# A change to a kernel

A Trainium2 kernel in raw Bass. Each change is traced through the code before it is run; then its result is given, and at the end why.

## The inputs

From the reference program:

~~~python
kernel_name = 'mk_xattn_ffn_d1_seqx_r2_37bf70'
~~~

The reference program's inputs, by name, type and shape:

~~~text
x: float32 [4, 1024, 1024]
ctx_2048: float32 [4, 1024, 1024]
L0_ffn_gate_w: float32 [1024, 32]
L0_ffn_w_gate: float32 [32, 1024, 704]
L0_ffn_w_up: float32 [32, 1024, 704]
L0_ffn_w_down: float32 [32, 704, 1024]
L0_ffn_sw_gate: float32 [1024, 1408]
L0_ffn_sw_up: float32 [1024, 1408]
L0_ffn_sw_down: float32 [1408, 1024]
~~~

## The kernel

This version passes the check below. Parts that the changes do not touch are left out, as marked.

~~~python
from contextlib import ExitStack
import concourse.bass as bass
from concourse import mybir
F32 = mybir.dt.float32
F16 = mybir.dt.float16
I32 = mybir.dt.int32
U32 = mybir.dt.uint32
ALU = mybir.AluOpType
ACT = mybir.ActivationFunctionType
AX = mybir.AxisListType
ds = bass.ds
P = 128
B, S, H = 4, 1024, 1024
E, TOPK, GROUPS, TOPG = 32, 6, 4, 2
M = 704
KH = H // P
KM = -(-M // P)
M_LAST = M - (KM - 1) * P
T = B * S
TT = T // P
BT = S // P
# ... lines 22 to 29 left out
GU = KH * 2 * M
WCOLS = GU + KM * H
CHUNKS = KH + KM
# ... lines 33 to 42 left out
class Chain:
    def __init__(self, engine, sem, base):
        self.engine, self.sem, self.base, self.n = engine, sem, base, 0
    def __call__(self, instruction):
        mark(self, instruction)
        wait_last(self)
def mark(step, instruction):
    step.n += 1
    instruction.then_inc(step.sem, 1)
def wait_last(step):
    if step.n:
        step.engine.wait_ge(step.sem, step.base + step.n)
def build(nc, x, ctx_in, gate_w, w_gate, w_up, w_down, sw_gate, sw_up, sw_down, out):
# ... lines 56 to 63 left out
    with ExitStack() as stack:
        def sb(name, shape, dt):
            return stack.enter_context(nc.sbuf_tensor(name, shape, dt))
        def psum(name, shape, dt):
            return stack.enter_context(nc.psum_tensor(name, shape, dt))
        def sem(name):
            return stack.enter_context(nc.semaphore(name))
        wts = sb("wts", [P, 2, 2, WCOLS], F16)
        stage = sb("stage", [P, STAGES, 2 * M], F32)
        xin = sb("xin", [P, 2, H], F16)
        xT_pair = sb("xT", [P, 2, 2 * KH, P], F16)
        xT = xT_pair[:, 0, :, :].rearrange("p (a k) n -> p a k n", a=2)
        sil = sb("sil", [P, 2, CH], F32)
        hid = sb("hid", [P, 2, CH], F32)
        hid_hl = sb("hid_hl", [P, 2 * M], F16)
# ... lines 79 to 84 stand in the diff
        gw_f = sb("gw_f", [P, KH * E], F32)
        gw = sb("gw", [P, 2, KH * E], F16)
        iota_e = sb("iota_e", [P, E], F32)
        iota_p = sb("iota_p", [P, 1], F32)
        iota_t = sb("iota_t", [P, SLOT_TILES], F32)
        amax_p, amax, safe, to_q, from_q = (sb(n, [P, 2, KH], F32) for n in (
            "amax_p", "amax", "safe", "to_q", "from_q"))
        stats_q, mv_q, stats_l, mv_l = (sb(n, [P, w], F32) for n, w in (
            ("stats_q", 12), ("mv_q", 2), ("stats_l", 12), ("mv_l", 2)))
        var_q, std_q, scale_q, shift_q = (sb(n, [P, 1], F32) for n in ("var_q", "std_q", "scale_q", "shift_q"))
        var_l, std_l, scale_l, shift_l = (sb(n, [P, 1], F32) for n in ("var_l", "std_l", "scale_l", "shift_l"))
        group8, group_top, expert_top = (sb(n, [P, 8], F32) for n in ("group8", "group_top", "expert_top"))
        group_idx, expert_idx = sb("group_idx", [P, 8], U32), sb("expert_idx", [P, 8], U32)
        group_f = sb("group_f", [P, TOPG], F32)
# ... lines 99 to 121 left out
        n_ct = 2 * KH * S
        cT = [area[:, 0:n_ct].rearrange("p (a k n) -> p a k n", a=2, k=KH) for area in (at_start, early)]
        xqT = xin[:, :, :].rearrange("p a (k n) -> p a k n", k=KH)
# ... lines 125 to 128 left out
        qin, quant, rnd, deq = ([area_rows(area, i).bitcast(F32) for area in (early, at_start)] for i in range(4))
# ... lines 130 to 135 left out
                     for ap in (early[:, 0:n_hot // 2], early[:, n_hot:2 * n_hot].bitcast(F32)))
        mask, pre_a, pre_b = (early[:, 2 * n_hot + TT * E * i:2 * n_hot + TT * E * (i + 1)]
                              .rearrange("p (t e) -> p t e", t=TT) for i in range(3))
        place = early[:, 2 * n_hot + TT * E * 3:2 * n_hot + TT * E * 5].bitcast(F32).rearrange("p (t e) -> p t e", t=TT)
        tab_cmp = early[0:1, 6 * H:6 * H + 2 * SLOT_TILES * E].bitcast(F32).rearrange("p (t e) -> p t e", t=SLOT_TILES)
        xsc = [early[:, 2 * H * i:2 * H * (i + 1)] for i in range(2)]
        zeros = early[:, 4 * H:6 * H]
        late = wts[:, 0, :, :].rearrange("p a c -> p (a c)").bitcast(F32)
        gat = [late[:, u * TOPK * H:(u + 1) * TOPK * H].rearrange("p (k d) -> p k d", k=TOPK) for u in range(2)]
        total = [late[:, (2 * TOPK + u) * H:(2 * TOPK + u + 1) * H] for u in range(2)]
        a_rows = [late[:, (2 * TOPK + 2 + u) * H:(2 * TOPK + 3 + u) * H] for u in range(2)]
        ps_t = psum("ps_t", [P, 2, H], F16)
        ps_gu = psum("ps_gu", [P, 4, 512], F32)
        ps_gu_flat = ps_gu[:, :, :].rearrange("p a n -> p (a n)")
# ... lines 150 to 155 stand in the diff
        conv_step, conv_done, weights_ready = (sem(n) for n in ("conv_step", "conv_done", "weights_ready"))
# ... lines 157 to 162 stand in the diff
            "var_q_ready", "std_q_ready", "scale_q_ready", "norm_q"))
        var_l_ready, std_l_ready, scale_l_ready, norm_l = (sem(n) for n in (
            "var_l_ready", "std_l_ready", "scale_l_ready", "norm_l"))
        x1_free, x2_high, x2_ready = (sem(n) for n in ("x1_free", "x2_high", "x2_ready"))
        tr_done, tr_free, attn_done, logits_done, logits_free, x1_out, x2_out = (sem(n) for n in (
            "tr_done", "tr_free", "attn_done", "logits_done", "logits_free", "x1_out", "x2_out"))
        ctx_step, mean_step, scale_step, x_step, ln_step, top_step = (sem(n) for n in (
            "ctx_step", "mean_step", "scale_step", "x_step", "ln_step", "top_step"))
        route_step, top_ready, sig_ready, mask_ready, rank_done, rank_used, slots_ready, tables_ready, pad_out = (
            sem(n) for n in ("route_step", "top_ready", "sig_ready", "mask_ready", "rank_done", "rank_used",
                             "slots_ready", "tables_ready", "pad_out"))
        xt_out = sem("xt_out")
        xin_in, xt_in, gu_done, silu_done = (sem(n) for n in ("xin_in", "xt_in", "gu_done", "silu_done"))
        hid_done, hid_high, hid_low, ht_in, down_done, d_free, d_out = (sem(n) for n in (
            "hid_done", "hid_high", "hid_low", "ht_in", "down_done", "d_free", "d_out"))
        act_turn, dve_turn, pool_turn = (sem(n) for n in ("act_turn", "dve_turn", "pool_turn"))
        comb_step, comb_done, o_out = (sem(n) for n in ("comb_step", "comb_done", "o_out"))
        zeros_ready, zeros_out = sem("zeros_ready"), sem("zeros_out")
        stage_in = [sem(f"stage_in{i}") for i in range(STAGES)]
        xsc_in = [sem(f"xsc_in{u}") for u in range(2)]
# ... lines 183 to 189 stand in the diff
        X_SETS = 2 * TT
        N_ALL = TT + FULL
        N_MAX = TT + SLOT_TILES
        assert TT % 2 == 0 and N_ALL % 2 == 0 and N_MAX % 2 == 0
        CTX_STEPS, MEAN_STEPS, X_STEPS, LN_STEPS, TOP_STEPS, COMB_STEPS = 5, 2, 6, 3, 10, 6
        def stage_of(o, c):
            return (o * CHUNKS + c) % STAGES
        def loads_of(o, c):
            return sum((g % STAGES) == stage_of(o, c) for g in range(o * CHUNKS + c + 1))
        def set_of_x(i):
            return i if isinstance(i, int) and i < 2 else i * 2 - 2
        def set_of_x2(i):
            return X_SETS - TT + i if isinstance(i, int) and i >= TT - 2 else i * 2 + 3
        pair_loads = [sum(g % STAGES == st for g in range(2 * CHUNKS)) for st in range(STAGES)]
        block = stack.enter_context(nc.Block())
        @block.sync
        def _(sp):
            def load_piece(o, c, gate, up, down):
                st = stage_of(o, c)
                if c < KH:
                    sp.dma_start(stage[:, st, 0:M], gate[c * P:(c + 1) * P, :]).then_inc(stage_in[st], 16)
                    sp.dma_start(stage[:, st, M:2 * M], up[c * P:(c + 1) * P, :]).then_inc(stage_in[st], 16)
                else:
                    r0 = (c - KH) * P
# ... lines 214 to 221 left out
            sp.dma_start(gw_f[:, :].rearrange("p (k e) -> p k e", k=KH),
                         gate_w.rearrange("(k p) e -> p k e", p=P)).then_inc(gw_in, 16)
            def load_q(kind, i):
                sp.wait_ge(qin_free[kind], i + 1)
                sp.dma_start(qin[kind], (x_rows, c_rows)[kind][ds(i * P, P), :]).then_inc(qin_in[kind], 16)
# ... lines 227 to 233 left out
                sp.wait_ge(x2_ready, i + 2)
                sp.dma_start(rows_x[ds(i * P, P), :], x2nat.rearrange("p a d -> p (a d)")).then_inc(x2_out, 16)
            def store_xt(i):
                sp.wait_ge(tr_free, set_of_x2(i) + 2)
                sp.dma_start(cols_x[ds(i * P, P), :], xT_pair[:, 0, :, :].rearrange("p k n -> p (k n)")).then_inc(xt_out, 16)
            load_q(CTX, 0)
            load_q(X, 0)
            load_res(0)
            with sp.Fori(1, BT + 1) as c:
                load_q(CTX, c)
            for c in range(STAGES):
                load_piece(0, c, *half_a)
            load_q(X, 1)
            load_q(X, 2)
# ... lines 248 to 275 stand in the diff
            store_xt(TT - 1)
            for c in range(STAGES + CLEAD - 1, CHUNKS):
                sp.wait_ge(conv_done, c - STAGES + 1)
                load_piece(0, c, *half_a)
            sp.wait_ge(slots_ready, 1)
            for u in range(2):
                sp.dma_start(xsc[u], rows_x[u * P:(u + 1) * P, :]).then_inc(xsc_in[u], 16)
            def zero_tile(t):
                sp.dma_start(rows_d[ds((N_ALL + t) * P, P), :], zeros.bitcast(F32)).then_inc(zeros_out, 16)
            assert EXTRA - 1 == 2 * (TT // 2 - 1)
            sp.wait_ge(zeros_ready, 1)
            with sp.Fori(1, TT // 2) as q:
                for u in range(2):
                    sp.wait_ge(scat_out[u], q * (16 * TOPK))
# ... lines 290 to 293 left out
            with sp.Fori(0, E // 2) as q:
# ... lines 295 to 313 left out
            side(1, 1)
            with sp.Fori(0, TT // 2 - 1) as q:
                for u in range(2):
                    store_out(q * 2 + u, u)
                    sp.wait_ge(o_out, q * 32 + 16 * (u + 1))
                    side(q * 2 + u + 2, u)
            store_out(TT - 2, 0)
            store_out(TT - 1, 1)
            sp.wait_ge(o_out, 16 * TT)
        @block.gpsimd
        def _(pool):
            g = nc.gpsimd
            g.memset(ident[:, :], 0.0).then_inc(pool_step, 1)
            g.memset(upper[:, :], 1.0).then_inc(pool_step, 1)
# ... lines 328 to 334 stand in the diff
                            pattern=[[1, P]], channel_multiplier=-1).then_inc(const_ready, 1)
            g.iota(iota_e[:, :], pattern=[[1, E]], base=0, channel_multiplier=0,
                   allow_small_or_imprecise_dtypes=True).then_inc(const_ready, 1)
            g.iota(iota_p[:, :], pattern=[[0, 1]], base=0, channel_multiplier=1,
                   allow_small_or_imprecise_dtypes=True).then_inc(const_ready, 1)
            g.iota(iota_t[:, :], pattern=[[1, SLOT_TILES]], base=0, channel_multiplier=0,
                   allow_small_or_imprecise_dtypes=True).then_inc(const_ready, 1)
            g.iota(row_n[:, :], pattern=[[1, LATE_ROWS]], base=N_ALL, channel_multiplier=0,
                   allow_small_or_imprecise_dtypes=True).then_inc(const_ready, 1)
            g.memset(amax[:, :, :], 0.0).then_inc(const_ready, 1)
            for kind in (X, CTX):
                pool.sem_inc(deq_ready[kind], 1)
            pool.sem_inc(x2_ready, 1)
            def split_piece(o, c, buf, pair=0):
                st = stage_of(o, c)
                cols, at = (2 * M, c * 2 * M) if c < KH else (H, GU + (c - KH) * H)
                high, low = wts[:, buf, 0, at:at + cols], wts[:, buf, 1, at:at + cols]
                raw = stage[:, st, 0:cols]
                step = pair * (4 * CHUNKS) + 2 * (o * CHUNKS + c)
                pool.wait_ge(stage_in[st], pair * (32 * pair_loads[st]) + 32 * loads_of(o, c))
                pool.sem_inc(pool_turn, 1)
                g.tensor_scalar(high, raw, WSCALE, 1.0, ALU.mult, ALU.mult).then_inc(conv_step, 1)
# ... lines 357 to 367 stand in the diff
                pool.wait_ge(unrounded[kind], i + 1)
                g.tensor_tensor(deq[kind].rearrange("p (k n) -> p k n", k=KH),
                                quant[kind].rearrange("p (k n) -> p k n", k=KH),
                                from_q[:, kind, :].unsqueeze(2).to_broadcast([P, KH, P]),
                                ALU.mult).then_inc(deq_ready[kind], 1)
            def low_of_nat(kind, i):
                pool.wait_ge(nat_high[kind], i + 1)
                g.tensor_tensor(nat[kind][:, 1, :], deq[kind], nat[kind][:, 0, :], ALU.subtract)\
                    .then_inc(nat_ready[kind], 1)
# ... lines 377 to 410 stand in the diff
                    pool.wait_ge(attn_done, TT - BT)
                    pool.wait_ge(ctr_done, TT + 1)
                split_piece(0, i - (TT - CLEAD + 1), 0)
            for c in range(CLEAD - 1, CHUNKS):
                split_piece(0, c, 0)
            pool.wait_ge(conv_done, CHUNKS)
# ... lines 417 to 427 stand in the diff
                        out=rows_x, out_offset=bass.IndirectOffsetOnAxis(ap=pad_now[:, u:u + 1], axis=0),
                        in_=zeros, in_offset=None, bounds_check=last_row, oob_is_err=False).then_inc(pad_out, 16)
            pad_four(0)
            with pool.Fori(1, E // 4) as q:
                pool.wait_ge(pad_out, q * 64)
                pad_four(q)
            with pool.Fori(0, TT // 2) as q:
                for u in range(2):
# ... lines 436 to 442 stand in the diff
                            out=rows_x, out_offset=bass.IndirectOffsetOnAxis(ap=slot_now[:, u, k:k + 1], axis=0),
                            in_=xsc[u], in_offset=None, bounds_check=last_row,
                            oob_is_err=False).then_inc(scat_out[u], 16)
            pool.wait_ge(zeros_out, 16 * (EXTRA + 1))
            pool.wait_ge(tables_ready, 1)
            pool.wait_ge(pad_out, 16 * E)
            for u in range(2):
                pool.wait_ge(scat_out[u], 16 * TOPK * TT // 2)
            with pool.Fori(0, E // 2) as q:
                for u in range(2):
                    done = pool.value_load(done_tab[0:1, ds(q * 2 + u, 1)], min_val=1, max_val=N_MAX)
                    pool.wait_ge(down_done, done)
                    pool.sem_inc(pool_turn, 1)
                    for c in range(CHUNKS):
                        split_piece(1 + u, c, 1 - u, q)
                    pool.wait_ge(conv_done, q * (2 * CHUNKS) + (2 + u) * CHUNKS)
                    pool.sem_inc(weights_ready, 1)
            done = pool.value_load(done_tab[0:1, E:E + 1], min_val=1, max_val=N_MAX)
            pool.wait_ge(down_done, done)
            pool.sem_inc(pool_turn, 1)
            for c in range(CHUNKS):
                split_piece(1, c, 1, E // 2)
            pool.wait_ge(conv_done, (E + 2) * CHUNKS)
            pool.sem_inc(weights_ready, 1)
            n_tiles = pool.value_load(count_tab[0:1, 0:1], min_val=N_ALL, max_val=N_MAX)
            pool.wait_ge(down_done, n_tiles)
            pool.wait_ge(d_out, n_tiles * 16 + 16)
            pool.sem_inc(pool_turn, 1)
            def gather(i, u, step):
                g.tensor_copy(slot_now[:, u, :], slot[:, ds(i, 1), :].rearrange("p a k -> p (a k)")
                              ).then_inc(pool_step, 1)
                pool.wait_ge(pool_step, step)
                pool.sem_inc(pool_turn, 1)
                for k in range(TOPK):
                    g.indirect_dma_start(
# ... lines 478 to 484 stand in the diff
                for u in range(2):
                    pool.wait_ge(comb_done, q * 2 + (u - 1))
                    gather(q * 2 + u, u, q * 2 + (u + 1 + step0))
        @block.tensor
        def _(pe):
            def transposes(src, to=ps_t):
                for a in range(2):
                    for k in range(KH):
                        last = nc.tensor.transpose(to[:, a, k * P:(k + 1) * P], src[:, a, k * P:(k + 1) * P],
                                                   ident[:, :])
                return last
            def three(dst, high, low, w_high, w_low, first, last):
                n = len(dst)
                for a, (left, right) in enumerate(((high, w_high), (high, w_low), (low, w_high))):
                    for c in range(n):
                        ins = nc.tensor.matmul(dst[c], left, right[c], start=(first and a == 0),
                                               stop=(last and a == 2))
                return ins
            pe.wait_ge(const_ready, CONSTS)
            pe.wait_ge(gw_ready, 1)
            pe.sem_inc(ctr_done, 1)
            def tr(src, t, ready, n):
                pe.wait_ge(ready, n)
                pe.wait_ge(tr_free, t + 1)
                transposes(src).then_inc(tr_done, 1)
            def tr_ctx(c):
# ... lines 511 to 516 stand in the diff
                tr(x2nat, set_of_x2(i), x2_ready, i + 2)
            def attend(i, b, x2_too=True):
                pe.wait_ge(tr_free, set_of_x(i) + 2)
                pe.wait_ge(ctr_free, (b + 1) * BT + 1)
                pe.wait_ge(x1_free, i + 1)
                for k in range(KH):
                    if x2_too and k == 3:
                        tr_x2(i - 2)
                    ins = three([ps_d[:, c, :] for c in range(2)], xqT[:, 0, k, :], xqT[:, 1, k, :],
                                [cT[b % 2][:, 0, k, c * 512:(c + 1) * 512] for c in range(2)],
                                [cT[b % 2][:, 1, k, c * 512:(c + 1) * 512] for c in range(2)], k == 0, k == KH - 1)
                ins.then_inc(attn_done, 1)
            def logits(i):
                pe.wait_ge(tr_free, set_of_x2(i) + 2)
                pe.wait_ge(logits_free, i + 1)
                for k in range(KH):
# ... lines 533 to 552 stand in the diff
                tr_x2(i)
                logits(i)
            pe.wait_ge(mask_ready, 1)
            half = TT // 2
            for c in range(2):
                nc.tensor.matmul(ps_gu[:, c, :], upper[:, :],
                                 mask[:, c * half:(c + 1) * half, :].rearrange("p t e -> p (t e)"),
                                 start=True, stop=False)
                nc.tensor.matmul(ps_gu[:, c, :], ones[:, :],
                                 pre_b[:, c * half:(c + 1) * half, :].rearrange("p t e -> p (t e)"),
                                 start=False, stop=True)
            nc.tensor.matmul(ps_gu[:, 2, 0:E], ones[:, :], mask[:, TT - 1, :], start=True, stop=False)
            nc.tensor.matmul(ps_gu[:, 2, 0:E], ones[:, :], pre_b[:, TT - 1, :], start=False,
                             stop=True).then_inc(rank_done, 1)
            pe.wait_ge(rank_used, 1)
            def gate_up(n, buf, u):
                for k in range(KH):
                    at = k * 2 * M
                    ins = three([ps_gu_flat[:, a:b] for a, b in GU_CUTS], xT_pair[:, u, k, :],
                                xT_pair[:, u, KH + k, :], [wts[:, buf, 0, at + a:at + b] for a, b in GU_CUTS],
                                [wts[:, buf, 1, at + a:at + b] for a, b in GU_CUTS], k == 0, k == KH - 1)
# ... lines 574 to 590 left out
            def by_buffer(product, n, which, u):
                if isinstance(which, int):
# ... lines 593 to 615 left out
            with pe.Fori(1, TT // 2) as q:
# ... lines 617 to 619 left out
            with pe.Fori(TT // 2, N_ALL // 2) as q:
# ... lines 621 to 623 left out
            with pe.Fori(N_ALL // 2, N_MAX // 2) as q:
# ... lines 625 to 629 left out
            with pe.Fori(1, TT // 2) as q:
# ... lines 631 to 634 left out
        def _(act):
            a = nc.scalar
            act.sem_inc(tr_free, 1)
            act.sem_inc(ctr_free, 1)
            act.sem_inc(norm_l, 1)
            act.sem_inc(d_free, 1)
            act.sem_inc(d_out, 16)
            act.sem_inc(x1_out, 16)
            act.sem_inc(x2_out, 16)
            def take(high, low, ps):
                for half, to in enumerate((high, low)):
                    last = a.activation(to, ps[:, half, :].rearrange("p (k n) -> p k n", k=KH), ACT.Copy)
# ... lines 647 to 653 left out
            def take_x2(i):
                act.wait_ge(tr_done, set_of_x2(i) + 1)
                if not isinstance(i, int) or i > 0:
                    act.wait_ge(xt_out, i * 16)
                    act.sem_inc(act_turn, 1)
# ... lines 659 to 665 left out
            def normalise_q(i):
                act.wait_ge(scale_q_ready, i + 1)
                a.activation(qin[X], qin[X], ACT.Identity, scale=scale_q[:, :], bias=shift_q[:, :]).then_inc(norm_q, 1)
# ... lines 669 to 679 left out
            def beside(i, j, b, x2_before=True, take_c=True, high_c=True, take_x=True, high_x=True, norm=True):
                if take_x:
                    take_q(i + 1)
                if take_c:
                    take_ctx(i + BT, j, b)
                root_l(i)
                if norm:
                    root_q(i + LEAD)
                    normalise_q(i + LEAD)
                normalise_l(i)
                if high_x:
                    high_of_nat(X, i + (LEAD - 1))
                if high_c:
                    high_of_nat(CTX, i + (CLEAD - 1))
                if x2_before:
                    take_x2(i - 1)
                high_of_x2(i)
            high_of_nat(CTX, 0)
            with act.Fori(0, BT - 2) as c:
                act.wait_ge(ctr_done, c + 2)
                high_of_nat(CTX, c + 1)
# ... lines 701 to 703 left out
            act.wait_ge(ctr_done, BT)
            high_of_nat(CTX, BT - 1)
            take_ctx(BT - 2, BT - 2, 0)
            take_ctx(BT - 1, BT - 1, 0)
            root_q(1)
            normalise_q(1)
            high_of_nat(X, 0)
# ... lines 711 to 713 left out
            high_of_nat(X, 1)
            high_of_nat(CTX, BT)
            beside(0, 0, 1, x2_before=False)
            for b in range(B - 2):
                with act.Fori(int(b == 0), BT) as j:
                    beside(j + b * BT, j, b + 1)
            with act.Fori(0, BT - 1) as j:
                beside(j + (B - 2) * BT, j, B - 1)
            beside(TT - BT - 1, BT - 1, B - 1, high_c=False)
            with act.Fori(TT - BT, TT - LEAD) as i:
                beside(i, None, None, take_c=False, high_c=False)
            beside(TT - 3, None, None, take_c=False, high_c=False, norm=False)
            beside(TT - 2, None, None, take_c=False, high_c=False, norm=False, high_x=False)
            beside(TT - 1, None, None, take_c=False, high_c=False, norm=False, high_x=False, take_x=False)
# ... lines 728 to 732 left out
            def turn_x(n, u):
                act.wait_ge(xin_in, (n - TT) * 16 + 16)
                act.sem_inc(act_turn, 1)
                act.dma_start_transpose(xT_pair[:, u, :, :],
                                        xin[:, :, :].rearrange("p a d -> p (a d)")).then_inc(xt_in, 16)
            def load_t(n, i, u):
                if not isinstance(n, int) or n > 0:
# ... lines 740 to 753 left out
            def turn_h(n, u, used=True):
# ... lines 755 to 758 left out
                act.sem_inc(act_turn, 1)
# ... lines 760 to 787 left out
            with act.Fori(1, TT // 2 - 2) as q:
# ... lines 789 to 796 left out
            with act.Fori(TT // 2 - 1, N_ALL // 2 - 2) as q:
# ... lines 798 to 808 left out
            with act.Fori(N_ALL // 2, N_MAX // 2) as q:
# ... lines 810 to 814 left out
            with act.Fori(1, TT // 2 - 1) as q:
# ... lines 816 to 820 left out
        def _(dve):
            v = nc.vector
            for free in (x1_free, logits_free, *qin_free):
                dve.sem_inc(free, 1)
            def blocks(ap):
                return ap.rearrange("p (k n) -> p k n", k=KH)
            def per_block(ap):
                return ap.unsqueeze(2).to_broadcast([P, KH, P])
            step = Chain(dve, gw_step, 0)
            dve.wait_ge(gw_in, 16)
            step(v.tensor_scalar(gw_f[:, :], gw_f[:, :], WSCALE, None, ALU.mult))
            step(v.tensor_copy(gw[:, 0, :], gw_f[:, :]))
            v.tensor_tensor(gw[:, 1, :], gw_f[:, :], gw[:, 0, :], ALU.subtract).then_inc(gw_ready, 1)
            dve.wait_ge(const_ready, CONSTS)
            def x_max(i, step):
                dve.wait_ge(norm_q, i + 1)
# ... lines 837 to 844 stand in the diff
                    tiles.append((X, i, Chain(dve, x_step, i * X_STEPS), ACT_EPS, 1.0))
                if c is not None:
                    tiles.append((CTX, c, Chain(dve, ctx_step, c * CTX_STEPS), W_EPS, WSCALE))
                next(choice, None)
                next(choice, None)
                next(choice, None)
                if i is not None:
                    x_max(i, tiles[0][2])
                for kind, n, step, eps, scale in tiles:
                    dve.wait_ge(deq_ready[kind], n + 1)
# ... lines 855 to 861 stand in the diff
                    v.tensor_scalar(from_q[:, kind, :], safe[:, kind, :], 1.0 / FP8_MAX, scale, ALU.mult, ALU.mult)
                    mark(step, v.reciprocal(to_q[:, kind, :], safe[:, kind, :]))
                    next(choice, None)
                for kind, n, step, eps, scale in tiles:
                    wait_last(step)
                    mark(step, v.tensor_scalar(to_q[:, kind, :], to_q[:, kind, :], FP8_MAX, None, ALU.mult))
                    next(choice, None)
                for kind, n, step, eps, scale in tiles:
                    wait_last(step)
                    v.tensor_tensor(blocks(quant[kind]), blocks(qin[kind]), per_block(to_q[:, kind, :]), ALU.mult)\
                        .then_inc(qin_free[kind], 1)
                    next(choice, None)
                for kind, n, step, eps, scale in tiles:
                    dve.wait_ge(qin_free[kind], n + 2)
                    mark(step, v.tensor_scalar(rnd[kind].bitcast(I32), quant[kind].bitcast(I32), EXP_MASK, None,
                                                ALU.bitwise_and))
                    next(choice, None)
                for kind, n, step, eps, scale in tiles:
                    wait_last(step)
                    mark(step, v.tensor_scalar(rnd[kind], rnd[kind], FP8_MIN_EXP, FP8_ROUND, ALU.max, ALU.mult))
                    next(choice, None)
                for kind, n, step, eps, scale in tiles:
# ... lines 884 to 889 left out
            def moments(step, src, stats, mv, var, ready):
                v.bn_stats(stats[:, 0:6], src[:, 0:512])
                step(v.bn_stats(stats[:, 6:12], src[:, 512:1024]))
                dve.sem_inc(dve_turn, 1)
                step(v.bn_aggr(mv, stats[:, :]))
                v.tensor_scalar(var, mv[:, 1:2], LN_EPS, None, ALU.add).then_inc(ready, 1)
            def x_moments(i):
                dve.wait_ge(qin_in[X], i * 16 + 16)
                moments(Chain(dve, mean_step, i * MEAN_STEPS), qin[X], stats_q, mv_q[:, :], var_q[:, :], var_q_ready)
# ... lines 899 to 920 left out
            def choosing(i):
                step = Chain(dve, top_step, i * TOP_STEPS)
                dve.wait_ge(logits_done, i + 1)
                mark(step, v.tensor_reduce(group8[:, 0:GROUPS], ps_logits.rearrange("p (g e) -> p g e", g=GROUPS), AX.X,
# ... lines 925 to 927 left out
                dve.sem_inc(dve_turn, 1)
                mark(step, v.max(group_top[:, :], group8[:, :]))
                yield
                wait_last(step)
                dve.sem_inc(dve_turn, 1)
                mark(step, v.max_index(group_idx[:, :], group_top[:, :], group8[:, :]))
                yield
                wait_last(step)
                mark(step, v.tensor_copy(group_f[:, :], group_idx[:, 0:TOPG]))
                yield
                wait_last(step)
                mark(step, v.tensor_scalar(chosen[:, :], iota_e[:, 0:GROUPS], group_f[:, 0:1], None, ALU.is_equal))
                yield
                wait_last(step)
                mark(step, v.scalar_tensor_tensor(out=chosen2[:, :], in0=iota_e[:, 0:GROUPS], scalar=group_f[:, 1:2],
# ... lines 943 to 945 left out
                mark(step, v.tensor_scalar(chosen[:, :], chosen2[:, :], -NEG, NEG, ALU.mult, ALU.add))
                yield
                wait_last(step)
                v.tensor_tensor(masked[:, :].rearrange("p (g e) -> p g e", g=GROUPS),
                                ps_logits.rearrange("p (g e) -> p g e", g=GROUPS),
                                chosen[:, :].unsqueeze(2).to_broadcast([P, GROUPS, E // GROUPS]),
# ... lines 952 to 954 left out
                dve.sem_inc(dve_turn, 1)
                mark(step, v.max(expert_top[:, :], masked[:, :]))
                yield
                wait_last(step)
                dve.sem_inc(dve_turn, 1)
                mark(step, v.max_index(expert_idx[:, :], expert_top[:, :], masked[:, :]))
                yield
                wait_last(step)
                v.tensor_copy(top_w[:, ds(i, 1), :].rearrange("p a k -> p (a k)"), expert_top[:, 0:TOPK])
                mark(step, v.tensor_copy(top_idx[:, ds(i, 1), :].rearrange("p a k -> p (a k)"), expert_idx[:, 0:TOPK]))
                yield
                wait_last(step)
                assert step.n == TOP_STEPS
            def choose(i):
# ... lines 969 to 996 stand in the diff
            with dve.Fori(2, TT - CLEAD) as i:
                beside(i)
            with dve.Fori(TT - CLEAD, TT - LEAD) as i:
                beside(i, ctx=False)
            with dve.Fori(TT - LEAD, TT) as i:
                beside(i, x=False, ctx=False)
            choose(TT - 2)
            choose(TT - 1)
            def hidden(n):
                dve.wait_ge(silu_done, n + 1)
                v.scalar_tensor_tensor(out=hid[:, :, :].rearrange("p a c -> p (a c)"), in0=ps_gu_flat[:, M:2 * M],
                                       scalar=HSCALE / WSCALE, in1=sil[:, :, :].rearrange("p a c -> p (a c)"), op0=ALU.mult, op1=ALU.mult).then_inc(hid_done, 1)
            def low_of_hidden(n):
# ... lines 1010 to 1040 left out
            dve.sem_inc(top_ready, 1)
# ... lines 1042 to 1044 left out
            for k in range(TOPK):
                last = v.tensor_tensor(hot[:, :, k, :], top_idx[:, :, k:k + 1].to_broadcast([P, TT, E]),
                                       iota_e[:, :].unsqueeze(1).to_broadcast([P, TT, E]), ALU.is_equal)
# ... lines 1048 to 1059 left out
            dve.sem_inc(mask_ready, 1)
            dve.wait_ge(sig_ready, 1)
            step(v.tensor_reduce(w_sum[:, :], top_w[:, :, :], AX.X, ALU.add))
            step(v.reciprocal(w_sum[:, :], w_sum[:, :]))
            step(v.tensor_tensor(top_w[:, :, :], top_w[:, :, :],
                                 w_sum[:, :].unsqueeze(2).to_broadcast([P, TT, TOPK]), ALU.mult))
            dve.wait_ge(rank_done, 1)
            step(v.tensor_copy(count[:, :], ps_gu[:, 2, 0:E]))
# ... lines 1068 to 1079 left out
            step(v.tensor_tensor(place, ps_gu[:, 0:2, :].rearrange("p a (t e) -> p (a t) e", e=E),
                                 first_slot[:, :].unsqueeze(1).to_broadcast([P, TT, E]), ALU.add))
            dve.sem_inc(rank_used, 1)
# ... lines 1083 to 1085 left out
            step(v.tensor_reduce(top_idx[:, :, :], prod, AX.X, ALU.add))
# ... lines 1087 to 1095 left out
            step(v.tensor_tensor(tab_cmp, iota_t[0:1, :].unsqueeze(2).to_broadcast([1, SLOT_TILES, E]),
                                 ends[0:1, :].unsqueeze(1).to_broadcast([1, SLOT_TILES, E]), ALU.is_ge))
            tile(1)
            step(v.tensor_reduce(expert_t[0:1, :], tab_cmp, AX.X, ALU.add))
# ... lines 1100 to 1120 left out
            dve.sem_inc(tables_ready, 1)
            with dve.Fori(3, N_ALL) as n:
                tile(n)
            n_tiles = dve.value_load(count_tab[0:1, 0:1], min_val=N_ALL, max_val=N_MAX)
            with dve.Fori(N_ALL, N_MAX) as n:
# ... lines 1126 to 1128 left out
            with dve.Fori(0, TT // 2 - 1) as q:
# ... lines 1130 to 1136 left out
def kernel(**inputs):
# ... lines 1138 to 1146 left out
    out = nc.dram_tensor("out_0", (B, S, H), F32, kind="ExternalOutput").ap()
# ... lines 1148 to 1150 left out
~~~

## The check

Each version is built for the chip and then run in the instruction-level simulator with its race detector on. The run must end, and the outputs must be finite and agree with the reference within bounds. A version can fail by a data race, a semaphore race, a deadlock, NaN or inf, wrong values, a read of memory that it has not written, or a refusal by the build. The simulator fills memory that was never written with NaN and refuses most reads of bytes that still belong to an earlier tile.

## Change 1, to the kernel above

~~~diff
--- before.py
+++ after.py
@@ -79,6 +79,9 @@
         hT = sb("hT", [P, 2, 2 * KM - 1, P], F16)
         dout = sb("dout", [P, H], F32)
         ident = sb("ident", [P, P], F16)
+        ident_f = sb("ident_f", [P, P], F32)
+        max_rows, max_all = sb("max_rows", [P, P], F32), sb("max_all", [P, P], F32)
+        max_one = sb("max_one", [P, 1], F32)
         upper = sb("upper", [P, P], F16)
         ones = sb("ones", [P, P], F16)
         ones_f = sb("ones_f", [P, E], F32)
@@ -150,6 +153,7 @@
         ps_d = psum("ps_d", [P, 2, 512], F32)
         ps_d_flat = ps_d[:, :, :].rearrange("p a n -> p (a n)")
         ps_logits = ps_gu[:, 0, 0:E]
+        ps_max = ps_gu[:, 1, 0:2 * P].rearrange("p (a n) -> p a n", a=2)
         ps_t_ctx = ps_gu[:, 2:4, :].rearrange("p a n -> p (a n)").bitcast(F16).rearrange("p (a d) -> p a d", a=2)
         const_ready, pool_step, gw_in, gw_step, gw_ready = (sem(n) for n in (
             "const_ready", "pool_step", "gw_in", "gw_step", "gw_ready"))
@@ -157,6 +161,7 @@
         kinds = ("x", "ctx")
         qin_in, qin_free, rounded, unrounded, deq_ready, nat_high, nat_ready = ([sem(f"{n}_{kind}") for kind in kinds]
             for n in ("qin_in", "qin_free", "rounded", "unrounded", "deq_ready", "nat_high", "nat_ready"))
+        max_turned, max_step, max_spread = (sem(n) for n in ("max_turned", "max_step", "max_spread"))
         xres_in, block_max, block_max_all, ctr_done, ctr_free = (sem(n) for n in (
             "xres_in", "block_max", "block_max_all", "ctr_done", "ctr_free"))
         var_q_ready, std_q_ready, scale_q_ready, norm_q = (sem(n) for n in (
@@ -183,7 +188,7 @@
         scat_out = [sem(f"scat_out{u}") for u in range(2)]
         gat_in = [sem(f"gat_in{u}") for u in range(2)]
         side_in = [sem(f"side_in{u}") for u in range(2)]
-        CONSTS = 10
+        CONSTS = 12
         X, CTX = 0, 1
         LEAD = 3
         CLEAD = BT + 2
@@ -248,28 +253,24 @@
             load_q(CTX, BT + 1)
             load_q(X, LEAD)
             load_q(CTX, CLEAD)
-            def stores(i):
+            def around(i, x=True, ctx=True, cols=True):
                 store_x1(i)
                 if not isinstance(i, int) or i < TT - 1:
                     load_res(i + 1)
+                if x:
+                    load_q(X, i + (LEAD + 1))
+                if ctx:
+                    load_q(CTX, i + (CLEAD + 1))
                 store_x2(i)
-            stores(0)
-            load_q(X, LEAD + 1)
-            load_q(CTX, CLEAD + 1)
+                if cols:
+                    store_xt(i - 1)
+            around(0, cols=False)
             with sp.Fori(1, TT - CLEAD - 1) as i:
-                stores(i)
-                load_q(X, i + (LEAD + 1))
-                load_q(CTX, i + (CLEAD + 1))
-                store_xt(i - 1)
+                around(i)
             with sp.Fori(TT - CLEAD - 1, TT - CLEAD + 1) as i:
-                stores(i)
-                load_q(X, i + (LEAD + 1))
-                store_xt(i - 1)
+                around(i, ctx=False)
             for i in range(TT - CLEAD + 1, TT):
-                stores(i)
-                store_xt(i - 1)
-                if i < TT - LEAD - 1:
-                    load_q(X, i + (LEAD + 1))
+                around(i, x=i < TT - LEAD - 1, ctx=False)
                 c = STAGES + i - (TT - CLEAD + 1)
                 sp.wait_ge(conv_done, c - STAGES + 1)
                 load_piece(0, c, *half_a)
@@ -328,7 +329,11 @@
             g.memset(ones[:, :], 1.0).then_inc(const_ready, 1)
             g.memset(ones_f[:, :], 1.0).then_inc(const_ready, 1)
             g.memset(group8[:, :], -3.0e38).then_inc(const_ready, 1)
-            pool.wait_ge(pool_step, 2)
+            g.memset(max_rows[:, :], 0.0).then_inc(const_ready, 1)
+            g.memset(ident_f[:, :], 0.0).then_inc(pool_step, 1)
+            pool.wait_ge(pool_step, 3)
+            g.affine_select(out=ident_f[:, :], in_=ident_f[:, :], compare_op=ALU.not_equal, fill=1.0, base=0,
+                            pattern=[[-1, P]], channel_multiplier=1).then_inc(const_ready, 1)
             g.affine_select(out=ident[:, :], in_=ident[:, :], compare_op=ALU.not_equal, fill=1.0, base=0,
                             pattern=[[-1, P]], channel_multiplier=1).then_inc(const_ready, 1)
             g.affine_select(out=upper[:, :], in_=upper[:, :], compare_op=ALU.is_gt, fill=0.0, base=0,
@@ -357,11 +362,6 @@
                 g.tensor_scalar(raw, raw, WSCALE, 1.0, ALU.mult, ALU.mult).then_inc(conv_step, 1)
                 pool.wait_ge(conv_step, step + 2)
                 g.tensor_tensor(low, raw, high, ALU.subtract).then_inc(conv_done, 1)
-            def all_max(c):
-                pool.wait_ge(block_max, c + 1)
-                pool.sem_inc(pool_turn, 1)
-                g.partition_all_reduce(amax[:, CTX, :], amax_p[:, CTX, :], P,
-                                       bass.bass_isa.ReduceOp.max).then_inc(block_max_all, 1)
             def dequantise(kind, i):
                 pool.wait_ge(rounded[kind], i + 1)
                 g.tensor_tensor(quant[kind], quant[kind], rnd[kind], ALU.subtract).then_inc(unrounded[kind], 1)
@@ -377,34 +377,26 @@
             def low_of_x2(i):
                 pool.wait_ge(x2_high, i + 1)
                 g.tensor_tensor(x2nat[:, 1, :], x2f, x2nat[:, 0, :], ALU.subtract).then_inc(x2_ready, 1)
-            def beside(i, ctx=True, next_ctx=True, x2=True):
+            def beside(i, ctx=True, x2=True):
                 dequantise(X, i + (LEAD - 1))
                 if ctx:
                     dequantise(CTX, i + (CLEAD - 1))
-                if next_ctx:
-                    all_max(i + CLEAD)
                 low_of_nat(X, i + (LEAD - 1))
                 if ctx:
                     low_of_nat(CTX, i + (CLEAD - 1))
                 if x2:
                     low_of_x2(i)
-            all_max(0)
-            with pool.Fori(0, BT - 1) as c:
+            with pool.Fori(0, BT) as c:
                 dequantise(CTX, c)
-                all_max(c + 1)
                 low_of_nat(CTX, c)
-            dequantise(CTX, BT - 1)
-            low_of_nat(CTX, BT - 1)
             dequantise(X, 0)
             low_of_nat(X, 0)
-            all_max(BT)
             beside(-1, x2=False)
-            with pool.Fori(0, TT - CLEAD) as i:
+            with pool.Fori(0, TT - CLEAD + 1) as i:
                 beside(i)
-            beside(TT - CLEAD, next_ctx=False)
             for i in range(TT - CLEAD + 1, TT):
                 if i < TT - LEAD + 1:
-                    beside(i, ctx=False, next_ctx=False)
+                    beside(i, ctx=False)
                 else:
                     low_of_x2(i)
                 if i == TT - CLEAD + 1:
@@ -417,11 +409,11 @@
             pool.sem_inc(weights_ready, 1)
             pool.wait_ge(slots_ready, 1)
             g.memset(zeros, 0.0).then_inc(pool_step, 1)
-            pool.wait_ge(pool_step, 3)
+            pool.wait_ge(pool_step, 4)
             pool.sem_inc(zeros_ready, 1)
             def pad_four(q):
                 g.tensor_copy(pad_now[:, :], pad_idx[:, ds(q * 4, 4)]).then_inc(pool_step, 1)
-                pool.wait_ge(pool_step, q + 4)
+                pool.wait_ge(pool_step, q + 5)
                 pool.sem_inc(pool_turn, 1)
                 for u in range(4):
                     g.indirect_dma_start(
@@ -436,7 +428,7 @@
                     pool.wait_ge(xsc_in[u], q * 16 + 16)
                     g.tensor_copy(slot_now[:, u, :], slot[:, ds(q * 2 + u, 1), :].rearrange("p a k -> p (a k)")
                                   ).then_inc(pool_step, 1)
-                    pool.wait_ge(pool_step, q * 2 + (u + 4 + E // 4))
+                    pool.wait_ge(pool_step, q * 2 + (u + 5 + E // 4))
                     pool.sem_inc(pool_turn, 1)
                     for k in range(TOPK):
                         g.indirect_dma_start(
@@ -478,7 +470,7 @@
                         out=gat[u][:, k, :], out_offset=None, in_=rows_d,
                         in_offset=bass.IndirectOffsetOnAxis(ap=slot_now[:, u, k:k + 1], axis=0),
                         bounds_check=last_row, oob_is_err=False).then_inc(gat_in[u], 16)
-            step0 = 3 + E // 4 + TT
+            step0 = 4 + E // 4 + TT
             gather(0, 0, step0 + 1)
             gather(1, 1, step0 + 2)
             with pool.Fori(1, TT // 2) as q:
@@ -511,6 +503,12 @@
                 pe.wait_ge(nat_ready[CTX], c + 1)
                 pe.wait_ge(ctr_free, c + 1)
                 transposes(nat[CTX], ps_t_ctx).then_inc(ctr_done, 1)
+            def turn_max(c):
+                pe.wait_ge(block_max, c + 1)
+                nc.tensor.transpose(ps_max[:, 0, :], max_rows[:, :], ident_f[:, :]).then_inc(max_turned, 1)
+            def spread_max(c):
+                pe.wait_ge(max_spread, c + 1)
+                nc.tensor.transpose(ps_max[:, 1, :], max_all[:, :], ident_f[:, :]).then_inc(block_max_all, 1)
             def tr_q(i):
                 tr(nat[X], set_of_x(i), nat_ready[X], i + 1)
             def tr_x2(i):
@@ -533,20 +531,42 @@
                     ins = three([ps_logits], xT[:, 0, k, :], xT[:, 1, k, :], [gw[:, 0, k * E:(k + 1) * E]],
                                 [gw[:, 1, k * E:(k + 1) * E]], k == 0, k == KH - 1)
                 ins.then_inc(logits_done, 1)
-            with pe.Fori(0, BT) as c:
+            turn_max(0)
+            spread_max(0)
+            with pe.Fori(0, BT - 1) as c:
+                turn_max(c + 1)
+                spread_max(c + 1)
                 tr_ctx(c)
+            tr_ctx(BT - 1)
             tr_q(0)
-            for i in (0, 1):
-                attend(i, 0, x2_too=False)
+            turn_max(BT)
+            spread_max(BT)
+            def step(i, b, x2=True, ctx=True, ctx_max=True):
+                attend(i, b, x2_too=x2)
+                if isinstance(i, int) and i == 0:
+                    turn_max(BT + 1)
+                    spread_max(BT + 1)
+                if ctx_max:
+                    turn_max(i + CLEAD)
                 tr_q(i + 1)
-                tr_ctx(i + BT)
-            for b in range(B):
-                with pe.Fori(max(2, b * BT), (b + 1) * BT - (b == B - 1)) as i:
-                    attend(i, b)
-                    tr_q(i + 1)
+                if x2:
                     logits(i - 2)
-                    if b < B - 1:
-                        tr_ctx(i + BT)
+                if ctx:
+                    tr_ctx(i + BT)
+                if ctx_max:
+                    spread_max(i + CLEAD)
+            step(0, 0, x2=False)
+            step(1, 0, x2=False)
+            with pe.Fori(2, BT) as i:
+                step(i, 0)
+            with pe.Fori(BT, 2 * BT) as i:
+                step(i, 1)
+            with pe.Fori(2 * BT, TT - CLEAD) as i:
+                step(i, 2)
+            with pe.Fori(TT - CLEAD, 3 * BT) as i:
+                step(i, 2, ctx_max=False)
+            with pe.Fori(3 * BT, TT - 1) as i:
+                step(i, 3, ctx=False, ctx_max=False)
             attend(TT - 1, B - 1)
             logits(TT - 3)
             for i in (TT - 2, TT - 1):
@@ -837,8 +857,13 @@
                 mark(step, v.tensor_reduce(amax[:, X, :], blocks(qin[X]), AX.X, ALU.max, apply_absolute_value=True))
             def ctx_max(c):
                 dve.wait_ge(qin_in[CTX], c * 16 + 16)
-                v.tensor_reduce(amax_p[:, CTX, :], blocks(qin[CTX]), AX.X, ALU.max, apply_absolute_value=True)\
+                v.tensor_reduce(max_rows[:, 0:KH], blocks(qin[CTX]), AX.X, ALU.max, apply_absolute_value=True)\
                     .then_inc(block_max, 1)
+            def ctx_spread(c):
+                dve.wait_ge(max_turned, c + 1)
+                v.tensor_reduce(max_one[:, :], ps_max[:, 0, :], AX.X, ALU.max).then_inc(max_step, 1)
+                dve.wait_ge(max_step, c + 1)
+                v.tensor_copy(max_all[:, :], max_one[:, :].to_broadcast([P, P])).then_inc(max_spread, 1)
             def quantise(i=None, c=None, choice=iter(())):
                 tiles = []
                 if i is not None:
@@ -855,7 +880,8 @@
                     if kind == CTX:
                         dve.wait_ge(block_max_all, n + 1)
                     wait_last(step)
-                    mark(step, v.tensor_scalar(safe[:, kind, :], amax[:, kind, :], eps, None, ALU.max))
+                    found = amax[:, X, :] if kind == X else ps_max[:, 1, 0:KH]
+                    mark(step, v.tensor_scalar(safe[:, kind, :], found, eps, None, ALU.max))
                     next(choice, None)
                 for kind, n, step, eps, scale in tiles:
                     wait_last(step)
@@ -969,28 +995,32 @@
                 for _ in choosing(i):
                     pass
             def beside(i, x=True, ctx=True, before=True):
+                if ctx:
+                    ctx_max(i + CLEAD)
                 residual(i)
+                if ctx:
+                    ctx_spread(i + CLEAD)
                 if x:
                     x_moments(i + LEAD)
                 x2_scale(i)
                 if x:
                     x_scale(i + LEAD)
-                if ctx:
-                    ctx_max(i + CLEAD)
                 if x:
                     quantise(i + LEAD, i + CLEAD if ctx else None, choosing(i - 2) if before else iter(()))
                 else:
                     choose(i - 2)
             with dve.Fori(0, BT) as c:
                 ctx_max(c)
+                ctx_spread(c)
                 quantise(c=c)
             x_moments(0)
             x_scale(0)
             quantise(0)
             for i in (1, 2):
+                ctx_max(i + (CLEAD - LEAD))
                 x_moments(i)
+                ctx_spread(i + (CLEAD - LEAD))
                 x_scale(i)
-                ctx_max(i + (CLEAD - LEAD))
                 quantise(i, i + (CLEAD - LEAD))
             beside(0, before=False)
             beside(1, before=False)
~~~

### Trace

1. Hunks in order.
- SBUF: adds `ident_f`, `max_rows`, `max_all` ([P,P] F32) and `max_one` ([P,1]), 1540 bytes a partition.
- PSUM: adds `ps_max`, columns 0 to 255 of bank 1 of `ps_gu`.
- Semaphores: adds `max_turned`, `max_step`, `max_spread`; `CONSTS` goes from 10 to 12.
- SP: `stores` becomes `around`, with `load_q` moved before `store_x2`.
- Pool: two memsets and one `affine_select` added, `all_max` removed, `pool_step` counts raised by one.
- PE: `turn_max` and `spread_max` added; the context loop is rearranged, and the attention loops become `step`.
- DVE: `ctx_max` writes `max_rows`, `ctx_spread` is new, `safe` for CTX reads `ps_max[:, 1, 0:KH]`, and the calls are reordered.

2. Constants. `max_rows` memset and the `ident_f` select each add one to `const_ready`, so 10 + 2 = 12. `pool_step` receives ident, upper and `ident_f`, giving 3, which `pool.wait_ge(pool_step, 3)` demands before the selects read. The zeros memset gives 4, `pad_four(0)` gives 5 = q + 5, the scatter starts at 5 + E//4, and `step0` is 4 + E//4 + TT. All agree.

3. Are the new bytes written before they are read? `max_rows[:, 8:128]` comes from the Pool memset, and both PE and DVE wait for `CONSTS` first. `max_rows[:, 0:KH]` comes from `ctx_max`, behind `block_max`. `max_all` is filled in full by the broadcast copy, behind `max_spread`. `max_one` is read after `dve.wait_ge(max_step, c + 1)`. Every read has a writer.

4. Operands and arithmetic. The transposes take F32 in, an F32 identity and F32 PSUM out, and the PSUM page lets a transpose write its input dtype. Row k < 8 of `ps_max[:, 0, :]` holds block k over 128 partitions; the reduction gives its maximum; the broadcast and second transpose put it in column k of every partition. This equals the removed all-reduce. DVE reads PSUM as a single tensor input, which is legal.

5. Bank 1, PE against DVE. The Trainium skill's page on PSUM makes two engines in one bank and quadrant an error, even at different columns. `spread_max(c)` waits on `max_spread`, which follows the reduction of `ps_max[:, 0, :]`. `turn_max(c + 1)` waits on `block_max` at c + 2, set by `ctx_max(c + 1)`. That instruction stands after `quantise(c)`, whose `wait_last` covers the `safe` read. Logits use bank 0 and the context transposes banks 2 and 3. No collision is seen.

6. Overwrites. `ctx_max(c + 1)` rewrites `max_rows` after `dve.wait_ge(max_turned, c + 1)` in `ctx_spread(c)`. `max_all` is rewritten by `ctx_spread(c + 1)` after `quantise(c)` waited for `block_max_all` at c + 1. Both are closed by waits on the writing engine.

7. Start loop, as waits. With B, S given, BT = 8, TT = 32, LEAD = 3, CLEAD = 10. PE runs `turn_max(0)`, `spread_max(0)`, then for c = 0: turn 1, spread 1, `tr_ctx(0)`. DVE reaches `ctx_max(1)` after `quantise(0)`, which needs `deq_ready[CTX]` 1 (the initial increment), and `block_max_all` 1 from `spread_max(0)`. In a middle trip c = 4, turn 5 needs `quantise(4)`, which needs `dequantise(3)`; Pool gets there after `low_of_nat(CTX, 2)`, whose ACT half waits for `ctr_done` 3, given by `tr_ctx(1)`. PE has issued up to `tr_ctx(3)` by then. At c = 6 the same margin holds, and turn 7 is the last. The loop runs.

8. The joint after that loop, in each engine's order.
PE: `tr_ctx(BT - 1)`, `tr_q(0)`, `turn_max(BT)`, `spread_max(BT)`.
DVE: `x_moments(0)`, `x_scale(0)`, `quantise(0)`, then for i = 1: `ctx_max(8)`, `x_moments(1)`, `ctx_spread(8)`, `x_scale(1)`, `quantise(1, 8)`.
Pool: `dequantise(X, 0)`, `low_of_nat(X, 0)`, `beside(-1)`.
ACT, unchanged: `take_ctx(BT - 1, BT - 1, 0)`, `root_q(1)`, `normalise_q(1)`, `high_of_nat(X, 0)`.
Question: can `ctx_spread(8)` get its transpose while `x_scale(1)` still stands behind it?

9. Follow the waits.
- `ctx_spread(8)` waits for `max_turned` 9, which only `turn_max(8)` supplies.
- PE issues `turn_max(8)` after `tr_q(0)`, whose `pe.wait_ge(ready, n)` is `nat_ready[X]` at 1.
- That comes from Pool's `low_of_nat(X, 0)`, which waits for `nat_high[X]` at 1.
- The supplier is ACT's `high_of_nat(X, 0)`, behind `normalise_q(1)`.
- `normalise_q(1)` has `act.wait_ge(scale_q_ready, i + 1)`, so it needs 2.
- The second increment belongs to `x_scale(1)`, which DVE issues after `ctx_spread(8)`.
The circle is DVE, PE, Pool, ACT, DVE. In the old order `x_scale(1)` followed `x_moments(1)` directly, and `ctx_max` had no wait on PE.

10. Can anything open the circle? The bodies of `x_scale` and `high_of_nat` are left out. The names and the i + 1 count of `normalise_q` nevertheless put one `scale_q_ready` increment in each `x_scale`. The initial increments printed on ACT, DVE and Pool cover `tr_free`, `ctr_free`, `norm_l`, `d_free`, `d_out`, `x1_out`, `x2_out`, `x1_free`, `logits_free`, `qin_free`, `deq_ready` and `x2_ready`; neither `scale_q_ready`, `nat_high` nor `nat_ready` is among them. Each engine blocks at its wait in its own instruction stream, so PE's matmul queue cannot move `turn_max(8)` past the wait in `tr_q(0)`. Nothing opens it.

11. Remaining places. In `step(0, ...)`, `turn_max(BT + 1)` comes after `attend(0)`, while DVE stands at `ctx_spread(9)` before `x_scale(2)`; `attend(0)` needs only `tr_q(0)` and the first batch's contexts, which do not depend on `x_scale(2)`. The SP reorder places loads before `store_x2`; a load waits only on `qin_free`. Neither place is reached in this version.

12. Weighing. Memory order on bank 1 and the new buffers is held by waits, the counts agree, and the start loop finishes. The circle in step 9 lies on every schedule, at the first X tile, before any attention. The simulation is forecast to stop there with DVE waiting for `max_turned` 9, PE for `nat_ready[X]`, Pool for `nat_high[X]` and ACT for `scale_q_ready`. The left-out bodies of `x_scale` and `high_of_nat` leave a doubt.

Verdict before the run: it deadlocks (chance of passing: 5 in 100).

### Result

The version deadlocked.

~~~text
DeadlockException: Deadlock detected!
simulate(): machine quiescent with 29 timeline(s) still parked — deadlock:
  core 0 I-1767: parked on SemWait { wait: SyncWait { sync_type: semaphore, id: 120, ant_name: Some("nat_ready_x"), wait_mode: sem_ge_imm, wait_value: Some(1), wait_reg: None }, receive_overhead_ns: 12 }
  core 0 I-5065: parked on SemWait { wait: SyncWait { sync_type: semaphore, id: 132, ant_name: Some("scale_q_ready"), wait_mode: sem_ge_imm, wait_value: Some(2), wait_reg: None }, receive_overhead_ns: 8 }
  core 0 I-6272: parked on SemWait { wait: SyncWait { sync_type: semaphore, id: 122, ant_name: Some("max_turned"), wait_mode: sem_ge_imm, wait_value: Some(9), wait_reg: None }, receive_overhead_ns: 7 }
[cut]
~~~

## Trying a fix

Step 9 of the trace found this fault. The message ties to it: DVE parks on `max_turned` 9 in `ctx_spread(8)`, PE on `nat_ready_x` 1 in `tr_q(0)`, ACT on `scale_q_ready` 2 in `normalise_q(1)`. The rest is cut. `x_scale(1)` must precede `ctx_spread(8)`. Moving only `turn_max(8)` leaves `ctx_spread(9)` before `x_scale(2)`.

~~~diff
--- before.py
+++ after.py
@@ -1020,6 +1020,6 @@
                 ctx_max(i + (CLEAD - LEAD))
                 x_moments(i)
+                x_scale(i)
                 ctx_spread(i + (CLEAD - LEAD))
-                x_scale(i)
                 quantise(i, i + (CLEAD - LEAD))
             beside(0, before=False)
~~~

`x_scale(1)` now lets ACT, Pool and PE reach `turn_max(8)`, and `x_scale(2)` precedes the wait on `turn_max(9)`, which stands behind `attend(0)`. No count or space changes, and `quantise` still follows both calls. In `beside`, `turn_max(i + CLEAD)` needs only `attend(i)` and earlier scales. The left-out ACT lines before `high_of_nat(X, 1)`, and a race that the early stop hid, are the remaining risks; passing is more likely than not. Chance of passing: 77 in 100.

The patched version passed the check.

The run confirms that the joint finishes; the patched version was not run on a chip. The patch cures the fault. PE starts `spread_max(BT)` only after `x_scale(1)`. "must precede" is too strong: `turn_max(BT)` itself waits only for `block_max`, so PE's order is another place. That `ctx_spread(9)` needed the move rests on left-out ACT lines. "needs only" omits `block_max` from `ctx_max(i + CLEAD)`.

## Why change 1 failed

The rule comes from the code: a wait holds everything behind it in its engine's stream. Before the change, the maximum across partitions was made on Pool, and DVE had no wait on PE between `x_moments(1)` and `x_scale(1)`. The Trainium skill's page on debugging hangs names an unsatisfiable set of semaphore waits as a usual cause, so a chip would likely hang too; not run.

The trace in hindsight. The forecast was right. Step 9, which names the whole circle, decided it and holds. Step 10 rested on the left-out bodies of `x_scale` and `high_of_nat`; the message and the passing patched version support its reading. Step 11 let `ctx_spread(9)` wait behind `attend(0)` by saying that `attend(0)` needs no `x_scale(2)`. That also rests on left-out ACT lines before `high_of_nat(X, 1)` and was not marked so. The patched version puts `x_scale(2)` ahead of `ctx_spread(9)`, so its pass does not test that claim.

To carry over. When a change makes one engine wait for another, list for each new wait what stands before its supplier in the supplying engine's stream, and follow those waits back, above all at the joints between loops, to see whether they need something behind the new wait.
